# A change to a kernel

A Trainium2 kernel in Tile. Each change is traced through the code before it is run; then its result is given, and at the end why.

## The kernel

This version passes the check below. Parts that the changes do not touch are left out, as marked.

~~~python
from contextlib import ExitStack
import concourse.bass as bass
import concourse.tile as tile
from concourse import mybir
from concourse.masks import make_identity
from concourse._compat import with_exitstack
F32 = mybir.dt.float32
BF16 = mybir.dt.bfloat16
I32 = mybir.dt.int32
AF = mybir.ActivationFunctionType
OP = mybir.AluOpType
AX = mybir.AxisListType
PSUM = bass.MemoryType.PSUM
# ... lines 14 to 19 stand in the diff
    ctx: ExitStack,
    tc: tile.TileContext,
    x: bass.AP,
    src: bass.AP,
    dst: bass.AP,
    g0_W0: bass.AP,
    g0_b0: bass.AP,
    g0_W1: bass.AP,
    g0_b1: bass.AP,
    g0_W2: bass.AP,
    g0_b2: bass.AP,
    f0_gate_w: bass.AP,
    f0_gate_b: bass.AP,
    f0_w1: bass.AP,
    f0_b1: bass.AP,
    f0_w2: bass.AP,
    f0_b2: bass.AP,
    f0_gamma: bass.AP,
    f0_beta: bass.AP,
    g1_W: bass.AP,
    g1_Wl: bass.AP,
    g1_Wr: bass.AP,
    g1_b: bass.AP,
    f1_gate_w: bass.AP,
    f1_gate_b: bass.AP,
    f1_w1: bass.AP,
    f1_b1: bass.AP,
    f1_w2: bass.AP,
    f1_b2: bass.AP,
    out: bass.AP,
):
    nc = tc.nc
    N, D = x.shape
    (NE,) = src.shape
    NT = -(-N // P)
    NP = NT * P
    LAST = N - (NT - 1) * P
    DC = D // P
    EC = -(-NE // P)
    NBATCH = -(-EC // CB)
    ECP = NBATCH * CB
    BLK = [(s, min(512, NP - s)) for s in range(0, NP, 512)]
    KG = 5
    assert NT % KG == 0 and LAST < P and D == 256
    assert (NP + 1) * NP + CB * P < 1 << 24
# ... lines 65 to 83 stand in the diff
        t = pool.tile([P, n], F32, name=name)
# ... lines 85 to 113 stand in the diff
        nc.sync.dma_start(X[:, t0:t0 + 8, :],
                          x[t0 * P:(t0 + 8) * P, :].rearrange("(t p) d -> p t d", p=P))
    nc.sync.dma_start(X[:LAST, NT - 1, :], x[(NT - 1) * P:N, :])
    gconst = tc.tile_pool(name="gconst", bufs=1)
    gc = gconst.__enter__()
    gw, gb = [], []
    for i, (w, b) in enumerate(((g0_W0, g0_b0), (g0_W1, g0_b1), (g0_W2, g0_b2))):
        wt = gc.tile([P, DC, D], F32, name=f"g0w{i}")
# ... lines 122 to 127 stand in the diff
            tc.add_manual_dep(d.ins, e.ins.name, mybir.DependencyInfo(
                mybir.DependencyClass.Sync, mybir.DependencyReason.DATA), reason="cnt is written")
    with tc.tile_pool(name="edges", bufs=1) as ed, \
            tc.tile_pool(name="ework", bufs=2) as ew, \
            tc.tile_pool(name="ps_key", bufs=2, space=PSUM) as ps_key, \
            tc.tile_pool(name="ps_deg", bufs=1, space=PSUM) as ps_deg:
        idx_i = ed.tile([P, 2, ECP], I32, name="idx_i")
        nc.gpsimd.memset(idx_i, NP - 1)
        full = NE // EC
        for s, v in enumerate((src, dst)):
            nc.sync.dma_start(idx_i[:full, s, :EC],
                              v[0:full * EC].rearrange("(p c) -> p c", c=EC))
            if NE > full * EC:
                nc.sync.dma_start(idx_i[full:full + 1, s, :NE - full * EC],
                                  v[full * EC:NE].rearrange("(p c) -> p c", p=1))
        zero = ed.tile([P, NP], F32, name="zero")
        nc.vector.memset(zero, 0.0)
        wrote[:] = [nc.scalar.dma_start(
            cnt[k * P:(k + KG) * P, :].rearrange("(k p) n -> p k n", p=P),
            zero[:, None, :].to_broadcast([P, KG, NP])) for k in range(0, NT, KG)]
        wrote.append(nc.scalar.dma_start(cnt[NP:NP + 1, :], zero[0:1, :]))
        idx_f = ed.tile([P, 2, ECP], F32, name="idx_f")
        nc.vector.tensor_copy(idx_f, idx_i)
        key = ed.tile([P, ECP], F32, name="key")
        nc.vector.scalar_tensor_tensor(key, idx_f[:, 0, :], float(NP), idx_f[:, 1, :],
                                       op0=OP.mult, op1=OP.add)
        lo_i = ed.tile([P, 2, ECP], I32, name="lo_i")
        hi_i = ed.tile([P, 2, ECP], I32, name="hi_i")
        nc.vector.tensor_single_scalar(lo_i, idx_i, P - 1, op=OP.bitwise_and)
        nc.vector.tensor_single_scalar(hi_i, idx_i, 7, op=OP.logical_shift_right)
        lo = ed.tile([P, 2, ECP], BF16, name="lo")
        hi = ed.tile([P, 2, ECP], BF16, name="hi")
        nc.vector.tensor_copy(lo, lo_i)
        nc.vector.tensor_copy(hi, hi_i)
        io_i = ed.tile([P, P], I32, name="io_i")
        nc.gpsimd.iota(io_i, pattern=[[1, P]], base=0, channel_multiplier=0)
        io_b = ed.tile([P, P], BF16, name="io_b")
        nc.vector.tensor_copy(io_b, io_i)
        BIG = 2 * CB * P
        wt_i = ed.tile([P, (2 * CB - 1) * P], I32, name="wt_i")
        nc.gpsimd.iota(wt_i, pattern=[[1, (2 * CB - 1) * P]], base=-(CB - 1) * P,
                       channel_multiplier=-1)
        weight = ed.tile([P, (2 * CB - 1) * P], F32, name="weight")
        nc.vector.tensor_scalar(weight, wt_i, 0.0, float(1 - BIG), op0=OP.is_lt, op1=OP.mult)
        nc.vector.tensor_scalar(weight, weight, float(BIG), None, op0=OP.add)
        dump_i = ed.tile([P, CB], I32, name="dump_i")
        nc.gpsimd.iota(dump_i, pattern=[[P, CB]], base=DUMP, channel_multiplier=1)
# ... lines 175 to 177 left out
        for b in range(NBATCH):
            c0 = b * CB
            krow = ps_key.tile([P, CB, P], F32, name="krow")
            for c in range(CB):
                nc.tensor.transpose(krow[:, c, :], key[:, c0 + c:c0 + c + 1].to_broadcast([P, P]), ident)
            s = ew.tile([P, CB], F32, name="eqs")
            for c in range(CB):
                junk = ew.tile([P, CB * P], BF16, name="junk")
                w0 = (CB - 1 - c) * P
                nc.vector.scalar_tensor_tensor(
                    junk, krow.rearrange("p c q -> p (c q)"), key[:, c0 + c:c0 + c + 1],
                    weight[:, w0:w0 + CB * P], op0=OP.is_equal, op1=OP.mult, accum_out=s[:, c:c + 1])
            s_i = ew.tile([P, CB], I32, name="s_i")
            nc.vector.tensor_copy(s_i, s)
            nc.vector.tensor_single_scalar(s_i, s_i, BIG - 1, op=OP.bitwise_and)
            again = ew.tile([P, CB], F32, name="again")
            nc.vector.tensor_scalar(again, s_i, 1.0, None, op0=OP.min)
            n_eq = ew.tile([P, CB], F32, name="n_eq", bufs=3)
            nc.vector.tensor_scalar(n_eq, s, 1.0 / BIG, None, op0=OP.mult)
            off = ew.tile([P, CB], F32, name="off")
            nc.vector.tensor_sub(off, dump, key[:, c0:c0 + CB])
            nc.vector.tensor_mul(off, off, again)
            at = ew.tile([P, CB], I32, name="at", bufs=3)
            nc.vector.tensor_tensor(at, off, key[:, c0:c0 + CB], op=OP.add)
            sent = []
            for c in range(CB):
                d = nc.gpsimd.indirect_dma_start(
                    out=cnt_flat, out_offset=bass.IndirectOffsetOnAxis(ap=at[:, c:c + 1], axis=0),
                    in_=n_eq[:, c:c + 1], in_offset=None, compute_op=OP.add)
                for e in sent:
                    tc.declare_no_dep(d.ins, e.ins, reason="edges of a batch go to different places")
                behind(d)
                sent.append(d)
            wrote[:] = sent
            for s in range(2):
                oh_lo = ew.tile([P, CB, P], BF16, name="oh_lo")
                nc.vector.tensor_tensor(
                    oh_lo, io_b[:, None, :].to_broadcast([P, CB, P]),
                    lo[:, s, c0:c0 + CB][:, :, None].to_broadcast([P, CB, P]), op=OP.is_equal)
                oh_hi = ew.tile([P, CB, NT], BF16, name="oh_hi")
                nc.vector.tensor_tensor(
                    oh_hi, io_b[:, None, :NT].to_broadcast([P, CB, NT]),
                    hi[:, s, c0:c0 + CB][:, :, None].to_broadcast([P, CB, NT]), op=OP.is_equal)
                for c in range(CB):
                    nc.tensor.matmul(deg[s], oh_lo[:, c, :], oh_hi[:, c, :],
                                     start=(b == 0 and c == 0),
                                     stop=(b == NBATCH - 1 and c == CB - 1))
        for s, n in enumerate((ns, nd)):
# ... lines 226 to 248 stand in the diff
                            nc.tensor.matmul(agg[f][:, :w], hin[:, kg + k, f * P:(f + 1) * P], a[:, k, :],
                                             start=(kg + k == 0), stop=(kg + k == NT - 1))
                aT = gp.tile([P, DC, 512], F32, name="aT")
                nc.vector.tensor_copy(aT[:, 0, :w], agg[0][:, :w])
                nc.scalar.copy(aT[:, 1, :w], agg[1][:, :w])
                for u in range(w // P):
                    t = s0 // P + u
                    po = ps_gout.tile([P, D], F32, name="gout")
                    for f in range(DC):
                        nc.tensor.matmul(po, aT[:, f, u * P:(u + 1) * P], gw[layer][:, f, :],
                                         start=(f == 0), stop=(f == DC - 1))
                    y = gp.tile([P, D], F32, name="gy", bufs=3)
# ... lines 261 to 269 stand in the diff
            pt = ps.tile([P, DC, P], F32, name="misc", tag="misc", bufs=2)
            for f in range(DC):
                nc.tensor.transpose(pt[:, f, :], H[:, t, f * P:(f + 1) * P], ident)
            if t % 2:
# ... lines 274 to 396 stand in the diff
        nc.sync.dma_start(wlr[0:NH, :], g1_Wl)
        nc.sync.dma_start(wlr[NH:2 * NH, :], g1_Wr)
        flat = HA.rearrange("p t d -> p (t d)")
        xT = flat[:OD, 0:NP]
        xa = flat[:, NP:NP + NT * (OD + 1)].rearrange("p (t o) -> p t o", o=OD + 1)
        er = g1.tile([P, NT, NH], F32, name="er")
        er02 = g1.tile([P, NT, NH], F32, name="er02")
        wlrT = g1.tile([OD, 2 * NH], F32, name="wlrT")
        wlb = g1.tile([OD, NH, P], F32, name="wlb")
        with tc.tile_pool(name="ps_pre", bufs=2, space=PSUM) as ps:
            transposed(HA, ps)
            pw = ps.tile([OD, 2 * NH], F32, name="pw", bufs=1)
            nc.tensor.transpose(pw, wlr, ident[:2 * NH, :2 * NH])
            nc.vector.tensor_copy(wlrT, pw)
            nc.vector.tensor_copy(wlb, wlrT[:, 0:NH, None].to_broadcast([OD, NH, P]))
            nc.vector.memset(xa[:, :, OD:OD + 1], 1.0)
            for s0, w in BLK:
                px = ps.tile([OD, 512], F32, name="px")
                for f in range(DC):
                    nc.tensor.matmul(px[:, :w], wg[:, f, :], hT[:, f, s0:s0 + w],
                                     start=(f == 0), stop=(f == DC - 1))
                nc.scalar.copy(xT[:, s0:s0 + w], px[:, :w])
            pe = ps.tile([P, NT, NH], F32, name="pe", bufs=1)
            for t in range(NT):
                px = ps.tile([P, OD], F32, name="px", tag="px")
                for f in range(DC):
                    nc.tensor.matmul(px, hT[:, f, t * P:(t + 1) * P], wg[:, f, :],
                                     start=(f == 0), stop=(f == DC - 1))
                nc.vector.tensor_copy(xa[:, t, 0:OD], px)
                nc.tensor.matmul(pe[:, t, :], xT[:, t * P:(t + 1) * P], wlrT[:, NH:2 * NH],
                                 start=True, stop=True)
            nc.vector.tensor_copy(er, pe)
            nc.vector.tensor_scalar(er02, er, 0.2, None, op0=OP.mult)
# ... lines 430 to 435 stand in the diff
                for h in range(NH):
                    pl = ps_gm.tile([P, 512], F32, name="pl", tag="gm")
                    nc.tensor.matmul(pl[:, :w], wlb[:, h, :], xT[:, s0:s0 + w], start=True, stop=True)
# ... lines 439 to 445 stand in the diff
                        pc = ps_cnt.tile([P, w], F32, name="pc", tag="pc")
                        for i in range(ns_):
                            nc.tensor.transpose(pc[:, i * P:(i + 1) * P], a[:, i, k * P:(k + 1) * P], ident)
                        e1 = gp.tile([P, NH, w], F32, name="e1", tag="e1", bufs=3)
                        e2 = gp.tile([P, NH, w], F32, name="e2", tag="e2")
                        for h in range(NH):
                            nc.scalar.activation(e1[:, h, :], elb[:, h, :], AF.Exp, bias=er[:, t, h:h + 1])
                            nc.scalar.activation(e2[:, h, :], elb[:, h, :], AF.Exp,
                                                 bias=er02[:, t, h:h + 1], scale=0.2)
                        nc.vector.tensor_tensor(e1, e1, e2, op=OP.max)
                        nc.vector.scalar_tensor_tensor(e1, e1, FLT_MAX, pc[:, None, :].to_broadcast([P, NH, w]),
                                                       op0=OP.min, op1=OP.mult)
                        for h in range(NH):
                            nc.tensor.matmul(att[h][:, :w], xa[:, t, :], e1[:, h, :],
                                             start=(t == 0), stop=(t == NT - 1))
                oT = gp.tile([OD + 1, NH, 512], F32, name="oT", bufs=1)
                for h in range(NH):
                    if h % 2:
                        nc.vector.tensor_copy(oT[:, h, :w], att[h][:, :w])
                    else:
                        nc.scalar.copy(oT[:, h, :w], att[h][:, :w])
                for i in range(ns_):
                    t = s0 // P + i
                    po = ps_gm.tile([P, NH, OD + 1], F32, name="po", tag="gm")
                    for h in range(NH):
                        nc.tensor.transpose(po[:, h, :], oT[:, h, i * P:(i + 1) * P],
                                            ident[:OD + 1, :OD + 1])
                    rs = gp.tile([P, NH], F32, name="rs")
                    nc.vector.tensor_scalar(rs, po[:, :, OD], 1e-12, None, op0=OP.max)
                    nc.vector.reciprocal(rs, rs)
                    g = gp.tile([P, NH, OD], F32, name="g")
                    nc.vector.tensor_tensor(g, po[:, :, 0:OD], rs[:, :, None].to_broadcast([P, NH, OD]),
                                            op=OP.mult)
                    nc.vector.tensor_tensor(g, g, gbias[:, None, :].to_broadcast([P, NH, OD]), op=OP.add)
                    gm = gp.tile([P, NH, OD], F32, name="gmin")
                    nc.vector.tensor_scalar(gm, g, 0.0, None, op0=OP.min)
                    nc.scalar.activation(gm, gm, AF.Exp)
# ... lines 483 to 510 stand in the diff
        'L1_ffn_gate_w', 'L1_ffn_gate_b', 'L1_ffn_W1', 'L1_ffn_b1', 'L1_ffn_W2', 'L1_ffn_b2']
def kernel(**inputs):
    import numpy as _np
    import concourse.bacc as _bacc
    from concourse.bass_utils import run_bass_kernel_spmd as _run
    nc = _bacc.Bacc("TRN2", target_bir_lowering=False, num_devices=1)
    arrays, args = {}, []
    for name in _INS:
        a = _np.ascontiguousarray(inputs[name])
        arrays[f"in_{name}_dram"] = a
        args.append(nc.dram_tensor(f"in_{name}_dram", a.shape, mybir.dt.from_np(a.dtype), kind="ExternalInput").ap())
    args.append(nc.dram_tensor("out_0_dram", tuple(inputs["x"].shape), F32, kind="ExternalOutput").ap())
    with tile.TileContext(nc) as tc:
        kernel_body(tc, *args)
    r = _run(nc, [arrays], core_ids=[0])
    return r.results[0]["out_0_dram"]
~~~

## The check

Each version is built for the chip and then run in the instruction-level simulator with its race detector on. The run must end, and the outputs must be finite and agree with the reference within bounds. A version can fail by a data race, a semaphore race, a deadlock, NaN or inf, wrong values, a read of memory that it has not written, or a refusal by the build. The simulator fills memory that was never written with NaN and refuses most reads of bytes that still belong to an earlier tile. Tile gives a tile its slot at its first write; tiles of one tag take their slots in the order in which the code first writes them, while other ready work may be reordered; a deadlock over slots is found when the kernel is built.

## Change 1, to the kernel above

~~~diff
--- before.py
+++ after.py
@@ -14,6 +14,7 @@
 DRAM = bass.MemoryType.DRAM
 P = 128
 CB = 8
+DM = 264
 FLT_MAX = 3.4028234663852886e38
 @with_exitstack
 def kernel_body(
@@ -65,19 +66,18 @@
     consts = ctx.enter_context(tc.tile_pool(name="consts", bufs=1))
     state = ctx.enter_context(tc.tile_pool(name="state", bufs=1))
     small = ctx.enter_context(tc.tile_pool(name="small", bufs=2))
-    loads = ctx.enter_context(tc.tile_pool(name="loads", bufs=4))
-    wpool = ctx.enter_context(tc.tile_pool(name="wpool", bufs=2))
     dram = ctx.enter_context(tc.tile_pool(name="dram", bufs=1, space=DRAM))
     cnt = dram.tile([NP + 1, NP], F32, name="cnt")
     cnt_flat = cnt.rearrange("r (c u) -> (r c) u", u=1)
     DUMP = NP * NP
+    assert NT * P == NP and DM > D + 4
     ident = consts.tile([P, P], F32, name="ident")
     make_identity(nc, ident)
     X = state.tile([P, NT, D], F32, name="X")
-    HA = state.tile([P, NT, D], F32, name="HA")
-    HB = state.tile([P, NT * D], F32, name="HB")
-    HBn = HB.rearrange("p (t d) -> p t d", d=D)
-    hT = HB.rearrange("p (c n) -> p c n", c=DC)
+    HA = state.tile([P, NT, DM], F32, name="HA")
+    HB = state.tile([P, NT * DM], F32, name="HB")
+    HBn = HB.rearrange("p (t d) -> p t d", d=DM)
+    hT = HB[:, :DC * NP].rearrange("p (c n) -> p c n", c=DC)
     ns = consts.tile([P, NT], F32, name="ns")
     nd = consts.tile([P, NT], F32, name="nd")
     def row_bcast(v, n, name, pool=consts):
@@ -85,29 +85,29 @@
         nc.sync.dma_start(t, bass.AP(tensor=v.tensor, offset=v.offset, ap=[[0, P], [1, n]]))
         return t
     def rsqrt(o, v, n):
-        s = small.tile([P, n], F32, name="rs_s")
+        s = small.tile([P, n], F32, name="rs_s", tag="rs_s")
         nc.scalar.activation(s, v, AF.Sqrt)
-        r = small.tile([P, n], F32, name="rs_r")
+        r = small.tile([P, n], F32, name="rs_r", tag="rs_r")
         nc.vector.reciprocal(r, s)
-        q = small.tile([P, n], F32, name="rs_q")
+        q = small.tile([P, n], F32, name="rs_q", tag="rs_q")
         nc.vector.tensor_mul(q, r, r)
         nc.vector.tensor_mul(q, q, v)
         nc.vector.tensor_scalar(q, q, -0.5, 1.5, op0=OP.mult, op1=OP.add)
         nc.vector.tensor_mul(o, r, q)
-    def moments(S):
-        mv = small.tile([P, NT, 2], F32, name="mv")
-        for t in range(NT):
+    def moments(S, t0=0, n=NT):
+        mv = small.tile([P, n, 2], F32, name="mv", tag="mv")
+        for i in range(n):
             st = small.tile([P, 6], F32, name="bnst", bufs=3)
-            nc.vector.bn_stats(st, S[:, t, :])
-            nc.vector.bn_aggr(mv[:, t, :], st)
-        v = small.tile([P, NT], F32, name="ve")
+            nc.vector.bn_stats(st, S[:, t0 + i, :D])
+            nc.vector.bn_aggr(mv[:, i, :], st)
+        v = small.tile([P, n], F32, name="ve", tag="ve")
         nc.vector.tensor_scalar(v, mv[:, :, 1], 1e-5, None, op0=OP.add)
-        r = small.tile([P, NT], F32, name="rstd")
-        rsqrt(r, v, NT)
+        r = small.tile([P, n], F32, name="rstd", tag="rstd")
+        rsqrt(r, v, n)
         return mv, r
-    def normalise(o, S, mv, r):
-        for t in range(NT):
-            nc.vector.tensor_scalar(o[:, t, :], S[:, t, :], mv[:, t, 0:1], r[:, t:t + 1],
+    def normalise(o, S, mv, r, t0=0, n=NT):
+        for i in range(n):
+            nc.vector.tensor_scalar(o[:, t0 + i, :D], S[:, t0 + i, :D], mv[:, i, 0:1], r[:, i:i + 1],
                                     op0=OP.subtract, op1=OP.mult)
     nc.vector.memset(X[:, NT - 1, :], 0.0)
     for t0 in range(0, NT - 1, 8):
@@ -122,6 +122,263 @@
         nc.sync.dma_start(wt, w.rearrange("(c p) f -> p c f", p=P))
         gw.append(wt)
         gb.append(row_bcast(b, D, f"g0b{i}", gc))
+    iota_i = consts.tile([P, P], I32, name="iota_i")
+    nc.gpsimd.iota(iota_i, pattern=[[1, P]], base=0, channel_multiplier=0)
+    iota_r = consts.tile([P, P], F32, name="iota_r")
+    nc.vector.tensor_copy(iota_r, iota_i)
+    part_i = consts.tile([P, 1], I32, name="part_i")
+    nc.gpsimd.iota(part_i, pattern=[[1, 1]], base=0, channel_multiplier=1)
+    part = consts.tile([P, 1], F32, name="part")
+    nc.vector.tensor_copy(part, part_i)
+    before = consts.tile([P, P], BF16, name="before")
+    nc.vector.tensor_scalar(before, iota_r, part, None, op0=OP.is_gt)
+    ones = consts.tile([P, P], BF16, name="ones")
+    nc.vector.memset(ones, 1.0)
+    ones_f = consts.tile([P, P], F32, name="ones_f")
+    nc.vector.memset(ones_f, 1.0)
+    part_b = consts.tile([P, P], F32, name="part_b")
+    nc.vector.tensor_copy(part_b, part.to_broadcast([P, P]))
+    real = consts.tile([P, 1], F32, name="real")
+    nc.vector.tensor_scalar(real, part, float(LAST), None, op0=OP.is_lt)
+    unreal = consts.tile([P, 1], F32, name="unreal")
+    nc.vector.tensor_scalar(unreal, part, float(LAST), None, op0=OP.is_ge)
+    tok2 = consts.tile([P, NT], F32, name="tok2")
+    nc.vector.tensor_scalar(tok2, iota_r[:, :NT], 2.0 * P, None, op0=OP.mult)
+    nc.vector.scalar_tensor_tensor(tok2, part.to_broadcast([P, NT]), 2.0, tok2, op0=OP.mult, op1=OP.add)
+    blank = consts.tile([P, DM], F32, name="blank")
+    nc.vector.memset(blank, 0.0)
+    nc.vector.tensor_scalar(blank[:, D:D + 1], part, float(2 * NP), None, op0=OP.add)
+    nc.vector.memset(blank[:, D + 1:D + 2], -1.0)
+    nc.vector.memset(blank[:, D + 4:D + 5], 1.0)
+    class Router:
+        def __init__(self, name, gate_w, gate_b, E, softmax, pool):
+            self.name, self.E, self.softmax = name, E, softmax
+            self.Q = E * NT + 3
+            self.TT = -(-2 * N // P) + E
+            self.rows = dram.tile([self.Q * P, DM], F32, name=f"rows_{name}")
+            self.res = dram.tile([2 * NP + self.TT * P, D], F32, name=f"res_{name}")
+            self.fills = []
+            v = self.rows.rearrange("(q p) m -> p q m", p=P)
+            for q in range(0, self.Q, 25):
+                n = min(25, self.Q - q)
+                self.fills.append(nc.scalar.dma_start(v[:, q:q + n, :],
+                                                      blank[:, None, :].to_broadcast([P, n, DM])))
+            self.sent = []
+            self.gwt = pool.tile([P, DC, E], F32, name=f"gw_{name}")
+            nc.sync.dma_start(self.gwt, gate_w.rearrange("(c p) e -> p c e", p=P))
+            self.gbt = row_bcast(gate_b, E, f"gb_{name}", pool)
+            self.cw = pool.tile([P, NT, E], F32, name=f"cw_{name}")
+            self.seen = pool.tile([P, NT + 1, E], BF16, name=f"seen_{name}")
+            nc.vector.memset(self.seen[:, 0, :], 0.0)
+            self.at0 = pool.tile([P, E], F32, name=f"at0_{name}")
+            nc.vector.tensor_scalar(self.at0, iota_r[:, :E], float(NP), None, op0=OP.mult)
+            self.neg = pool.tile([P, E], F32, name=f"neg_{name}")
+            nc.vector.tensor_scalar(self.neg, iota_r[:, :E], float(-E), None, op0=OP.add)
+        def route(self, H, t0, U, work, psum):
+            E, nm = self.E, self.name
+            def wt(name, shape, dt=F32):
+                return work.tile(shape, dt, name=f"{name}_{nm}", tag=f"{name}_{nm}")
+            def bc(v):
+                return v[:, :, None].to_broadcast([P, U, E])
+            hb = wt("hb", [P, DC, U * P])
+            for u in range(U):
+                pt = psum([P, DC, P])
+                for f in range(DC):
+                    nc.tensor.transpose(pt[:, f, :], H[:, t0 + u, f * P:(f + 1) * P], ident)
+                nc.scalar.copy(hb[:, :, u * P:(u + 1) * P], pt)
+            pg = psum([P, U, E])
+            for u in range(U):
+                for f in range(DC):
+                    nc.tensor.matmul(pg[:, u, :], hb[:, f, u * P:(u + 1) * P], self.gwt[:, f, :],
+                                     start=(f == 0), stop=(f == DC - 1))
+            lg = wt("lg", [P, U, E])
+            nc.vector.tensor_tensor(lg, pg, self.gbt[:, None, :].to_broadcast([P, U, E]), op=OP.add)
+            if self.softmax:
+                m = wt("lmax", [P, U])
+                nc.vector.tensor_reduce(m, lg, axis=AX.X, op=OP.max)
+                nc.vector.tensor_tensor(lg, lg, bc(m), op=OP.subtract)
+                nc.scalar.activation(lg, lg, AF.Exp)
+                sm = wt("lsum", [P, U])
+                nc.vector.tensor_reduce(sm, lg, axis=AX.X, op=OP.add)
+                nc.vector.reciprocal(sm, sm)
+                nc.vector.tensor_tensor(lg, lg, bc(sm), op=OP.mult)
+            nb = self.neg[:, None, :].to_broadcast([P, U, E])
+            hots, tops, firsts = [], [], []
+            cur = lg
+            for i in range(2):
+                m = wt(f"top{i}", [P, U])
+                nc.vector.tensor_reduce(m, cur, axis=AX.X, op=OP.max)
+                eq = wt(f"eq{i}", [P, U, E])
+                nc.vector.tensor_tensor(eq, cur, bc(m), op=OP.is_equal)
+                nc.vector.tensor_tensor(eq, eq, nb, op=OP.mult)
+                first = wt(f"first{i}", [P, U])
+                nc.vector.tensor_reduce(first, eq, axis=AX.X, op=OP.min)
+                oh = wt(f"oh{i}", [P, U, E])
+                nc.vector.tensor_tensor(oh, nb, bc(first), op=OP.is_equal)
+                hots.append(oh)
+                tops.append(m)
+                firsts.append(first)
+                if i == 0:
+                    rest = wt("rest", [P, U, E])
+                    nc.vector.scalar_tensor_tensor(rest, oh, -2.0 if self.softmax else -3e38, lg,
+                                                   op0=OP.mult, op1=OP.add)
+                    cur = rest
+            meta = H[:, t0:t0 + U, D:DM]
+            nc.vector.tensor_copy(meta[:, :, 0], tok2[:, t0:t0 + U])
+            nc.vector.tensor_scalar(meta[:, :, 1], firsts[1], float(E), None, op0=OP.add)
+            if self.softmax:
+                nc.vector.tensor_copy(meta[:, :, 2], tops[0])
+                nc.vector.tensor_copy(meta[:, :, 3], tops[1])
+            else:
+                ex = wt("ex", [P, U])
+                nc.vector.tensor_sub(ex, tops[1], tops[0])
+                nc.scalar.activation(ex, ex, AF.Exp)
+                p1 = wt("p1", [P, U])
+                nc.vector.tensor_scalar(p1, ex, 1.0, None, op0=OP.add)
+                nc.vector.reciprocal(meta[:, :, 2], p1)
+                nc.vector.tensor_mul(meta[:, :, 3], ex, meta[:, :, 2])
+            nc.vector.memset(meta[:, :, 4:], 0.0)
+            cw = self.cw[:, t0:t0 + U, :]
+            w2 = wt("w2", [P, U, E])
+            nc.vector.tensor_tensor(cw, hots[0], bc(meta[:, :, 2]), op=OP.mult)
+            nc.vector.tensor_tensor(w2, hots[1], bc(meta[:, :, 3]), op=OP.mult)
+            nc.vector.tensor_tensor(cw, cw, w2, op=OP.add)
+            both = wt("both", [P, U, E], BF16)
+            nc.vector.tensor_tensor(both, hots[0], hots[1], op=OP.add)
+            end = t0 + U == NT
+            if end:
+                nc.vector.tensor_scalar(both[:, U - 1, :], both[:, U - 1, :], real, None, op0=OP.mult)
+            for u in range(U):
+                nc.vector.tensor_tensor(self.seen[:, t0 + u + 1, :], self.seen[:, t0 + u, :], both[:, u, :],
+                                        op=OP.add)
+            pr = psum([P, U, E])
+            nc.tensor.matmul(pr, before, both, start=True, stop=False)
+            nc.tensor.matmul(pr, ones, self.seen[:, t0:t0 + U, :], start=False, stop=True)
+            row = wt("row", [P, U, E])
+            nc.vector.tensor_tensor(row, pr, self.at0[:, None, :].to_broadcast([P, U, E]), op=OP.add)
+            for i in range(2):
+                at = wt(f"at{i}", [P, U])
+                nc.vector.tensor_tensor(hots[i], hots[i], row, op=OP.mult)
+                nc.vector.tensor_reduce(at, hots[i], axis=AX.X, op=OP.add)
+                if end:
+                    off = wt(f"off{i}", [P, 1])
+                    nc.vector.tensor_scalar(off, part, float((E * NT + 1 + i) * P), unreal, op0=OP.add, op1=OP.mult)
+                    nc.vector.scalar_tensor_tensor(at[:, U - 1:U], at[:, U - 1:U], real, off,
+                                                   op0=OP.mult, op1=OP.add)
+                at_i = wt(f"at_i{i}", [P, U], I32)
+                nc.vector.tensor_copy(at_i, at)
+                for u in range(U):
+                    d = nc.gpsimd.indirect_dma_start(
+                        out=self.rows, out_offset=bass.IndirectOffsetOnAxis(ap=at_i[:, u:u + 1], axis=0),
+                        in_=H[:, t0 + u, :], in_offset=None)
+                    for e in self.sent:
+                        tc.declare_no_dep(d.ins, e.ins, reason="every token has rows of its own")
+                    self.sent.append(d)
+        def plan(self, b1, pool, psum):
+            E, TT = self.E, self.TT
+            pn = psum([E + 1, 1])
+            nc.tensor.matmul(pn[:E, :], self.seen[:, NT, :], ones[:, 0:1], start=True, stop=True)
+            n_i = pool.tile([E, 1], I32, name="n_i")
+            nc.vector.tensor_copy(n_i, pn[:E, :])
+            nc.vector.tensor_single_scalar(n_i, n_i, P - 1, op=OP.add)
+            nc.vector.tensor_single_scalar(n_i, n_i, 7, op=OP.logical_shift_right)
+            tiles = pool.tile([E, 1], BF16, name="tiles")
+            nc.vector.tensor_copy(tiles, n_i)
+            ps_ = psum([E + 1, 1])
+            nc.tensor.matmul(ps_, before[:E, :E + 1], tiles, start=True, stop=True)
+            s0 = pool.tile([E + 1, 1], F32, name="s0")
+            nc.vector.tensor_copy(s0, ps_)
+            s1 = pool.tile([E + 1, 1], F32, name="s1")
+            nc.vector.memset(s1, 1e6)
+            nc.vector.tensor_tensor(s1[:E, :], s0[:E, :], tiles, op=OP.add)
+            mine = pool.tile([E + 1, TT], F32, name="mine")
+            nc.vector.tensor_scalar(mine, iota_r[:E + 1, :TT], s0, None, op0=OP.is_ge)
+            nc.vector.scalar_tensor_tensor(mine, iota_r[:E + 1, :TT], s1, mine, op0=OP.is_lt, op1=OP.mult)
+            base = pool.tile([E + 1, 1], F32, name="base")
+            nc.vector.scalar_tensor_tensor(base, part[:E + 1, :], float(NT), s0, op0=OP.mult, op1=OP.subtract)
+            place = pool.tile([E + 1, TT], F32, name="place")
+            nc.vector.scalar_tensor_tensor(place, iota_r[:E + 1, :TT], base, mine, op0=OP.add, op1=OP.mult)
+            pe = psum([P, 2, TT])
+            nc.tensor.matmul(pe[:, 0, :], part_b[:E, :], mine[:E, :], start=True, stop=True)
+            nc.tensor.matmul(pe[:, 1, :], ones_f[:E + 1, :], place, start=True, stop=True)
+            self.ebc = pool.tile([P, TT], F32, name="ebc")
+            nc.vector.tensor_copy(self.ebc, pe[:, 0, :])
+            self.where = pool.tile([1, 2, TT], I32, name="where")
+            nc.vector.tensor_copy(self.where[:, 0, :], pe[0:1, 0, :])
+            nc.vector.tensor_scalar(self.where[:, 1, :], pe[0:1, 1, :], float(E * NT), None, op0=OP.min)
+            F = b1.shape[1]
+            FC = F // P
+            b1t = pool.tile([E, F], F32, name="b1t")
+            nc.sync.dma_start(b1t, b1)
+            self.b1s = pool.tile([P, FC, TT], F32, name="b1s")
+            pb = psum([P, FC, TT])
+            for c in range(FC):
+                nc.tensor.matmul(pb[:, c, :], b1t[:, c * P:(c + 1) * P], mine[:E, :], start=True, stop=True)
+            nc.vector.tensor_copy(self.b1s, pb)
+        def experts(self, w1, w2, b2, func, base, pool, psum, psy):
+            E, TT, F = self.E, self.TT, w1.shape[2]
+            FC = F // P
+            rows3 = self.rows.rearrange("(q p) m -> q p m", p=P)
+            b2t = pool.tile([E, D], F32, name="b2t")
+            nc.sync.dma_start(b2t, b2)
+            self.done = []
+            for j in range(TT):
+                e = nc.sync.value_load(self.where[0:1, 0, j:j + 1], min_val=0, max_val=E - 1)
+                q = nc.sync.value_load(self.where[0:1, 1, j:j + 1], min_val=0, max_val=self.Q - 1)
+                xs = pool.tile([P, DM], F32, name="xs", bufs=4)
+                nc.sync.dma_start(xs, rows3[bass.ds(q, 1), :, :].rearrange("o p m -> p (o m)"))
+                w1t = pool.tile([P, DC, F], F32, name="w1t", bufs=3)
+                nc.sync.dma_start(w1t, w1[bass.ds(e, 1), :, :].rearrange("o (c p) f -> p (o c) f", p=P))
+                w2t = pool.tile([P, FC, D], F32, name="w2t", bufs=3)
+                nc.sync.dma_start(w2t, w2[bass.ds(e, 1), :, :].rearrange("o (c p) d -> p (o c) d", p=P))
+                pt = psum([P, DC, P])
+                for f in range(DC):
+                    nc.tensor.transpose(pt[:, f, :], xs[:, f * P:(f + 1) * P], ident)
+                xsT = pool.tile([P, DC, P], F32, name="xsT", bufs=3)
+                nc.vector.tensor_copy(xsT, pt)
+                ph = psy([P, FC, P], "ph")
+                for c in range(FC):
+                    for f in range(DC):
+                        nc.tensor.matmul(ph[:, c, :], w1t[:, f, c * P:(c + 1) * P], xsT[:, f, :],
+                                         start=(f == 0), stop=(f == DC - 1))
+                hid = pool.tile([P, FC, P], F32, name="hid", bufs=3)
+                for c in range(FC):
+                    nc.scalar.activation(hid[:, c, :], ph[:, c, :], func, bias=self.b1s[:, c, j:j + 1])
+                py = psy([P, D], "py")
+                for c in range(FC):
+                    nc.tensor.matmul(py, hid[:, c, :], w2t[:, c, :], start=(c == 0), stop=(c == FC - 1))
+                m = [xs[:, D + i:D + i + 1] for i in range(5)]
+                ej = self.ebc[:, j:j + 1]
+                second = pool.tile([P, 1], F32, name="second", bufs=3)
+                nc.vector.tensor_scalar(second, m[1], ej, None, op0=OP.is_equal)
+                to = pool.tile([P, 1], F32, name="to", bufs=3)
+                nc.vector.scalar_tensor_tensor(to, m[4], float(P * j), m[0], op0=OP.mult, op1=OP.add)
+                to_i = pool.tile([P, 1], I32, name="to_i", bufs=3)
+                nc.vector.tensor_tensor(to_i, to, second, op=OP.add)
+                g = pool.tile([P, 1], F32, name="g", bufs=3)
+                nc.vector.tensor_scalar(g, m[1], ej, m[2], op0=OP.not_equal, op1=OP.mult)
+                nc.vector.scalar_tensor_tensor(g, second, m[3], g, op0=OP.mult, op1=OP.add)
+                y = pool.tile([P, D], F32, name="y", bufs=3)
+                nc.vector.tensor_scalar(y, py, g, None, op0=OP.mult)
+                d = nc.gpsimd.indirect_dma_start(
+                    out=self.res, out_offset=bass.IndirectOffsetOnAxis(ap=to_i, axis=0), in_=y, in_offset=None)
+                for o in self.done:
+                    tc.declare_no_dep(d.ins, o.ins, reason="every row has a place of its own")
+                self.done.append(d)
+                if j < NT:
+                    pc = psum([E, P])
+                    nc.tensor.transpose(pc, self.cw[:, j, :], ident)
+                    cT = pool.tile([E, P], F32, name="cT", bufs=3)
+                    nc.scalar.copy(cT, pc)
+                    pi = psum([P, D])
+                    nc.tensor.matmul(pi, cT, b2t, start=True, stop=True)
+                    nc.vector.tensor_tensor(base[:, j, :D], base[:, j, :D], pi, op=OP.add)
+        def results(self, base, t, pool):
+            n = LAST if t == NT - 1 else P
+            r = pool.tile([P, 2, D], F32, name="r", bufs=4)
+            nc.sync.dma_start(r[:n], self.res[2 * P * t:2 * (P * t + n), :].rearrange("(p k) d -> p k d", k=2))
+            for k in range(2):
+                nc.vector.tensor_tensor(base[:n, t, :D], base[:n, t, :D], r[:n, k, :], op=OP.add)
     wrote = []
     def behind(d):
         for e in wrote:
@@ -226,23 +483,29 @@
             g = small.tile([P, NT], F32, name="degs")
             nc.vector.tensor_scalar(g, deg[s], 1.0, None, op0=OP.max)
             rsqrt(n, g, NT)
+    R0 = Router("m0", f0_gate_w, f0_gate_b, f0_gate_w.shape[1], False, consts)
+    R1 = Router("m1", f1_gate_w, f1_gate_b, f1_gate_w.shape[1], True, consts)
     mv, r = moments(X)
     rn = small.tile([P, NT], F32, name="rn")
     nc.vector.tensor_mul(rn, r, ns)
     normalise(HA, X, mv, rn)
-    def load_cnt(ap, shape):
+    def load_cnt(loads, ap, shape):
         t = loads.tile(shape, F32, name="cload", tag="cload")
         behind(nc.sync.dma_start(t, ap))
         return t
     with tc.tile_pool(name="gcn", bufs=2) as gp, \
+            tc.tile_pool(name="gloads", bufs=4) as loads, \
             tc.tile_pool(name="ps_agg", bufs=2, space=PSUM) as ps_agg, \
-            tc.tile_pool(name="ps_gout", bufs=3, space=PSUM) as ps_gout:
+            tc.tile_pool(name="ps_gout", bufs=2, space=PSUM) as ps_gout, \
+            tc.tile_pool(name="ps_gmisc", bufs=2, space=PSUM) as ps_gmisc:
+        def misc(shape):
+            return ps_gmisc.tile(shape, F32, name="misc", tag="misc")
         for layer in range(3):
-            hin, hout = ((HA, HBn), (HBn, HA), (HA, X))[layer]
+            hin, hout = ((HA, HBn), (HBn, HA), (HA, None))[layer]
             for s0, w in BLK:
                 agg = [ps_agg.tile([P, 512], F32, name=f"agg{f}") for f in range(DC)]
                 for kg in range(0, NT, KG):
-                    a = load_cnt(cnt[kg * P:(kg + KG) * P, s0:s0 + w].rearrange("(k p) n -> p k n", p=P),
+                    a = load_cnt(loads, cnt[kg * P:(kg + KG) * P, s0:s0 + w].rearrange("(k p) n -> p k n", p=P),
                                  [P, KG, w])
                     for k in range(KG):
                         for f in range(DC):
@@ -261,9 +524,13 @@
                     nc.vector.scalar_tensor_tensor(y, po, nd[:, t:t + 1], gb[layer],
                                                    op0=OP.mult, op1=OP.add)
                     if layer < 2:
-                        nc.scalar.activation(hout[:, t, :], y, AF.Relu, scale=ns[:, t:t + 1])
+                        nc.scalar.activation(hout[:, t, :D], y, AF.Relu, scale=ns[:, t:t + 1])
                     else:
                         nc.vector.tensor_add(X[:, t, :], X[:, t, :], y)
+                if layer == 2:
+                    mv, r = moments(X, s0 // P, w // P)
+                    normalise(HBn, X, mv, r, s0 // P, w // P)
+                    R0.route(HBn, s0 // P, w // P, gp, misc)
     gconst.__exit__(None, None, None)
     def transposed(H, ps):
         for t in range(NT):
@@ -274,123 +541,31 @@
                 nc.vector.tensor_copy(hT[:, :, t * P:(t + 1) * P], pt)
             else:
                 nc.scalar.copy(hT[:, :, t * P:(t + 1) * P], pt)
-    def logits_of(gate_w, gate_b, E, pool, ps):
-        gwt = pool.tile([P, DC, E], F32, name="gate_w")
-        nc.sync.dma_start(gwt, gate_w.rearrange("(c p) e -> p c e", p=P))
-        gbt = pool.tile([P, E], F32, name="gate_b")
-        nc.sync.dma_start(gbt, bass.AP(tensor=gate_b.tensor, offset=gate_b.offset, ap=[[0, P], [1, E]]))
-        pg = ps.tile([P, NT, E], F32, name="misc", tag="misc", bufs=2)
-        for t in range(NT):
-            for f in range(DC):
-                nc.tensor.matmul(pg[:, t, :], hT[:, f, t * P:(t + 1) * P], gwt[:, f, :],
-                                 start=(f == 0), stop=(f == DC - 1))
-        lg = pool.tile([P, NT, E], F32, name="logits")
-        nc.vector.tensor_tensor(lg, pg, gbt[:, None, :].to_broadcast([P, NT, E]), op=OP.add)
-        return lg
-    def bc(v, E):
-        return v[:, :, None].to_broadcast([P, NT, E])
-    def top2(v, E, drop, pool):
-        io = pool.tile([P, E], I32, name="io_e")
-        nc.gpsimd.iota(io, pattern=[[1, E]], base=-E, channel_multiplier=0)
-        iof = pool.tile([P, E], F32, name="iof")
-        nc.vector.tensor_copy(iof, io)
-        iob = iof[:, None, :].to_broadcast([P, NT, E])
-        hots, tops = [], []
-        cur = v
-        for i in range(2):
-            m = pool.tile([P, NT], F32, name=f"top{i}")
-            nc.vector.tensor_reduce(m, cur, axis=AX.X, op=OP.max)
-            eq = pool.tile([P, NT, E], F32, name=f"eq{i}")
-            nc.vector.tensor_tensor(eq, cur, bc(m, E), op=OP.is_equal)
-            nc.vector.tensor_tensor(eq, eq, iob, op=OP.mult)
-            first = pool.tile([P, NT], F32, name=f"first{i}")
-            nc.vector.tensor_reduce(first, eq, axis=AX.X, op=OP.min)
-            oh = pool.tile([P, NT, E], F32, name=f"oh{i}")
-            nc.vector.tensor_tensor(oh, iob, bc(first, E), op=OP.is_equal)
-            hots.append(oh)
-            tops.append(m)
-            if i == 0:
-                rest = pool.tile([P, NT, E], F32, name="rest")
-                nc.vector.scalar_tensor_tensor(rest, oh, -drop, v, op0=OP.mult, op1=OP.add)
-                cur = rest
-        return hots, tops
-    def experts(w1, b1, w2, b2, func, cw, base, acc, pool, ps, done=None):
-        E, _, F = w1.shape
-        FC = F // P
-        b1r = pool.tile([E * FC, P], F32, name="b1r")
-        nc.sync.dma_start(b1r, b1.rearrange("e (c p) -> (e c) p", p=P))
-        pb = ps.tile([P, E * FC], F32, name="misc", tag="misc", bufs=2)
-        nc.tensor.transpose(pb, b1r, ident[:E * FC, :E * FC])
-        b1T = pool.tile([P, E * FC], F32, name="b1T")
-        nc.vector.tensor_copy(b1T, pb)
-        b2t = pool.tile([E, D], F32, name="b2t")
-        nc.sync.dma_start(b2t, b2)
-        for t in range(NT):
-            pc = ps.tile([E, P], F32, name="misc", tag="misc", bufs=2)
-            nc.tensor.transpose(pc, cw[:, t, :], ident)
-            cT = pool.tile([E, P], F32, name="cT", bufs=2)
-            nc.scalar.copy(cT, pc)
-            pi = ps.tile([P, D], F32, name="py", bufs=3)
-            nc.tensor.matmul(pi, cT, b2t, start=True, stop=True)
-            nc.vector.tensor_tensor(acc[:, t, :], pi, base[:, t, :], op=OP.add)
-        for e in range(E):
-            w1t = wpool.tile([P, DC, F], F32, name="w1t")
-            nc.sync.dma_start(w1t, w1[e].rearrange("(c p) f -> p c f", p=P))
-            w2t = wpool.tile([P, FC, D], F32, name="w2t")
-            nc.sync.dma_start(w2t, w2[e].rearrange("(c p) d -> p c d", p=P))
-            for s0, w in BLK:
-                hid = pool.tile([P, FC, 512], F32, name="hid", bufs=2)
-                for c in range(FC):
-                    ph = ps.tile([P, 512], F32, name="ph", bufs=3)
-                    for f in range(DC):
-                        nc.tensor.matmul(ph[:, :w], w1t[:, f, c * P:(c + 1) * P], hT[:, f, s0:s0 + w],
-                                         start=(f == 0), stop=(f == DC - 1))
-                    nc.scalar.activation(hid[:, c, :w], ph[:, :w], func,
-                                         bias=b1T[:, e * FC + c:e * FC + c + 1])
-                for u in range(w // P):
-                    t = s0 // P + u
-                    py = ps.tile([P, D], F32, name="py", bufs=3)
-                    for c in range(FC):
-                        nc.tensor.matmul(py, hid[:, c, u * P:(u + 1) * P], w2t[:, c, :],
-                                         start=(c == 0), stop=(c == FC - 1))
-                    nc.vector.scalar_tensor_tensor(acc[:, t, :], py, cw[:, t, e:e + 1], acc[:, t, :],
-                                                   op0=OP.mult, op1=OP.add)
-                    if done is not None and e == E - 1:
-                        done(t)
     gamma = row_bcast(f0_gamma, D, "gamma")
     beta = row_bcast(f0_beta, D, "beta")
-    mv, r = moments(X)
-    normalise(HA, X, mv, r)
     with tc.tile_pool(name="moe0", bufs=1) as mp, tc.tile_pool(name="ps_moe0", bufs=2, space=PSUM) as ps:
-        transposed(HA, ps)
-        E = f0_gate_w.shape[1]
-        lg = logits_of(f0_gate_w, f0_gate_b, E, mp, ps)
-        (oh1, oh2), (m1, m2) = top2(lg, E, 3e38, mp)
-        ex = mp.tile([P, NT], F32, name="ex")
-        nc.vector.tensor_sub(ex, m2, m1)
-        nc.scalar.activation(ex, ex, AF.Exp)
-        p1 = mp.tile([P, NT], F32, name="p1")
-        nc.vector.tensor_scalar(p1, ex, 1.0, None, op0=OP.add)
-        nc.vector.reciprocal(p1, p1)
-        p2 = mp.tile([P, NT], F32, name="p2")
-        nc.vector.tensor_mul(p2, ex, p1)
-        cw = mp.tile([P, NT, E], F32, name="cw")
-        nc.vector.tensor_tensor(cw, oh1, bc(p1, E), op=OP.mult)
-        nc.vector.tensor_tensor(oh2, oh2, bc(p2, E), op=OP.mult)
-        nc.vector.tensor_tensor(cw, cw, oh2, op=OP.add)
-        experts(f0_w1, f0_b1, f0_w2, f0_b2, AF.Relu, cw, HA, HA, mp, ps)
-        mv, r = moments(HA)
-        normalise(HA, HA, mv, r)
-        for t in range(NT):
-            nc.vector.tensor_mul(HA[:, t, :], HA[:, t, :], gamma)
-            nc.vector.tensor_add(HA[:, t, :], HA[:, t, :], beta)
-            nc.vector.tensor_add(X[:, t, :], X[:, t, :], HA[:, t, :])
-    mv, r = moments(X)
-    normalise(HA, X, mv, r)
+        def misc0(shape):
+            return ps.tile(shape, F32, name="misc", tag="misc", bufs=3)
+        def big0(shape, name):
+            return ps.tile(shape, F32, name=name, tag=name, bufs=2)
+        R0.plan(f0_b1, mp, misc0)
+        R0.experts(f0_w1, f0_w2, f0_b2, AF.Relu, HBn, mp, misc0, big0)
+        for t0 in range(0, NT, KG):
+            for t in range(t0, t0 + KG):
+                R0.results(HBn, t, mp)
+            mv, r = moments(HBn, t0, KG)
+            normalise(HBn, HBn, mv, r, t0, KG)
+            for t in range(t0, t0 + KG):
+                nc.vector.tensor_mul(HBn[:, t, :D], HBn[:, t, :D], gamma)
+                nc.vector.tensor_add(HBn[:, t, :D], HBn[:, t, :D], beta)
+                nc.vector.tensor_add(X[:, t, :], X[:, t, :], HBn[:, t, :D])
+            mv, r = moments(X, t0, KG)
+            normalise(HA, X, mv, r, t0, KG)
     OD = g1_W.shape[1]
     NH = g1_Wl.shape[0]
     gbias = row_bcast(g1_b, OD, "gbias")
-    with tc.tile_pool(name="gat", bufs=2) as gp, tc.tile_pool(name="gat1", bufs=1) as g1:
+    with tc.tile_pool(name="gat", bufs=2) as gp, tc.tile_pool(name="gat1", bufs=1) as g1, \
+            tc.tile_pool(name="aloads", bufs=3) as loads:
         wg = g1.tile([P, DC, OD], F32, name="wg")
         nc.sync.dma_start(wg, g1_W.rearrange("(c p) o -> p c o", p=P))
         wlr = g1.tile([2 * NH, OD], F32, name="wlr")
@@ -430,6 +605,8 @@
         with tc.tile_pool(name="ps_att", bufs=1, space=PSUM) as ps_att, \
                 tc.tile_pool(name="ps_cnt", bufs=2, space=PSUM) as ps_cnt, \
                 tc.tile_pool(name="ps_gm", bufs=2, space=PSUM) as ps_gm:
+            def gmisc(shape):
+                return ps_gm.tile(shape, F32, name="misc", tag="gm")
             for s0, w in BLK:
                 ns_ = w // P
                 elb = gp.tile([P, NH, w], F32, name="elb", tag="elb", bufs=1)
@@ -439,7 +616,7 @@
                     nc.scalar.copy(elb[:, h, :], pl[:, :w])
                 att = [ps_att.tile([OD + 1, 512], F32, name=f"att{h}") for h in range(NH)]
                 for kg in range(0, NT, KG):
-                    a = load_cnt(cnt[s0:s0 + w, kg * P:(kg + KG) * P].rearrange("(i p) n -> p i n", p=P),
+                    a = load_cnt(loads, cnt[s0:s0 + w, kg * P:(kg + KG) * P].rearrange("(i p) n -> p i n", p=P),
                                  [P, ns_, KG * P])
                     for k in range(KG):
                         t = kg + k
@@ -483,28 +660,20 @@
                     nc.vector.scalar_tensor_tensor(g, g, 0.0, gm, op0=OP.max, op1=OP.add)
                     nc.vector.scalar_tensor_tensor(X[:, t, :], g.rearrange("p h o -> p (h o)"), -1.0,
                                                    X[:, t, :], op0=OP.add, op1=OP.add)
-    mv, r = moments(X)
-    normalise(HA, X, mv, r)
+                mv, r = moments(X, s0 // P, ns_)
+                normalise(HBn, X, mv, r, s0 // P, ns_)
+                R1.route(HBn, s0 // P, ns_, gp, gmisc)
     with tc.tile_pool(name="moe1", bufs=1) as mp, tc.tile_pool(name="ps_moe1", bufs=2, space=PSUM) as ps:
-        transposed(HA, ps)
-        E = f1_gate_w.shape[1]
-        lg = logits_of(f1_gate_w, f1_gate_b, E, mp, ps)
-        m = mp.tile([P, NT], F32, name="lmax")
-        nc.vector.tensor_reduce(m, lg, axis=AX.X, op=OP.max)
-        nc.vector.tensor_tensor(lg, lg, bc(m, E), op=OP.subtract)
-        nc.scalar.activation(lg, lg, AF.Exp)
-        sm = mp.tile([P, NT], F32, name="lsum")
-        nc.vector.tensor_reduce(sm, lg, axis=AX.X, op=OP.add)
-        nc.vector.reciprocal(sm, sm)
-        nc.vector.tensor_tensor(lg, lg, bc(sm, E), op=OP.mult)
-        (oh1, oh2), _ = top2(lg, E, 2.0, mp)
-        cw = mp.tile([P, NT, E], F32, name="cw")
-        nc.vector.tensor_tensor(cw, oh1, oh2, op=OP.add)
-        nc.vector.tensor_tensor(cw, cw, lg, op=OP.mult)
-        def store(t):
+        def misc1(shape):
+            return ps.tile(shape, F32, name="misc", tag="misc", bufs=3)
+        def big1(shape, name):
+            return ps.tile(shape, F32, name=name, tag=name, bufs=2)
+        R1.plan(f1_b1, mp, misc1)
+        R1.experts(f1_w1, f1_w2, f1_b2, AF.Gelu, X, mp, misc1, big1)
+        for t in range(NT):
+            R1.results(X, t, mp)
             n = LAST if t == NT - 1 else P
             nc.sync.dma_start(out[t * P:t * P + n, :], X[:n, t, :])
-        experts(f1_w1, f1_b1, f1_w2, f1_b2, AF.Gelu, cw, X, X, mp, ps, store)
 _INS = ['x', 'src', 'dst', 'L0_gnn_W0', 'L0_gnn_b0', 'L0_gnn_W1', 'L0_gnn_b1', 'L0_gnn_W2', 'L0_gnn_b2',
         'L0_ffn_gate_w', 'L0_ffn_gate_b', 'L0_ffn_w1', 'L0_ffn_b1', 'L0_ffn_w2', 'L0_ffn_b2',
         'L0_ffn_gamma', 'L0_ffn_beta', 'L1_gnn_W', 'L1_gnn_Wl', 'L1_gnn_Wr', 'L1_gnn_b',
~~~

### Trace

1. Hunks in order.
- `DM = 264`: row width with 8 metadata columns.
- `loads` and `wpool` leave the outer scope; `HA` and `HB` widen to `DM`; `hT` becomes `HB[:, :DC * NP]`.
- `rsqrt`, `moments` and `normalise` take a range `t0, n` and explicit tags.
- New constants and class `Router`: DRAM tiles `rows` and `res`, indirect scatters, `value_load` with dynamic DMAs, PSUM through callbacks.
- `R0` and `R1` are built; pool `gloads`; `ps_gout` 3 to 2; new `ps_gmisc`.
- Layer 2 normalises into `HBn` and routes per block.
- Dense experts are replaced by `plan`, `experts`, `results`.
- Pool `aloads`, bufs 3.
- `gmisc` shares tag `gm`.
- `load_cnt` takes the pool.
- GAT normalises into `HBn` and routes; moe1 is sparse, then stores.

2. Sizes. N is not printed. The X load runs in groups of 8 over NT-1 tiles, and `NT % 5 == 0`, so NT is 25, 65, and so on. `(NP + 1) * NP < 1 << 24` needs NP below 4096, hence NT = 25 and NP = 3200. `BLK` has six blocks of 512 and one of 128, so U = 4, last U = 1. TT = 49 + E or 50 + E. E and F are not printed.

3. PSUM banks. GCN: `agg0`, `agg1` at 2 each, `gout` 2, `misc` 2, total 8; `[P, 2, 128]` fp32 is 1 KiB. moe: `misc` 3, `ph` 2, `py` 2; with F up to 512, `ph` is at most 2 KiB, total 7. `pb` is FC·TT·4 bytes, under 1 KiB for FC = 4. GAT adds no tag. In `ph` each group c closes before c+1 starts, so no open sum loses its bits. All of this fits if F ≤ 512.

4. SBUF. X is 25,600 B; HA and HB are 26,400 B each. `gloads` takes the 40 KiB that `loads` held. `aloads` is 3 × 4 × 640 × 4 = 30,720 B, less than before, and `wpool` is gone. The router adds `hb`, 2 × 4 KiB, and small tiles. The moe pools no longer sit beside `loads`. Growth is small.

5. Pool order: does `consts` still take tiles while `gconst` is open? The passing code opened `gconst` the same way, but R0 and R1 tiles are new there. How the builder places these, the Trainium skill does not say.

6. Unwritten columns. GCN reads `hin[..., f*P:(f+1)*P]`, columns below 256 only. The scatter reads `H[:, t0 + u, :]`, all 264: `normalise` writes `:D`, the `meta` lines write columns 0 to 3, and `memset(meta[:, :, 4:])` the rest. In GAT, `flat` covers HA linearly; `xT` and `xa` are written before being read, and 3200 + 25·(OD+1) stays below 6600 for OD = 64. Every read has a writer.

7. Aliasing of `HB`. Layer 2 reads HA and writes `HBn`, whose last reader was layer 1. In moe0, `normalise(HA, X, ...)` fills HA before `transposed(HA, ps)` overwrites `hT`, and `HBn` has by then been added to X. In GAT, `hT` is read only in `ps_pre`; the block loop reads `xT`, `xa`, `er`. So `normalise(HBn, X, ...)` there destroys nothing live. These are tile accesses that Tile tracks.

8. Ranks. `before[p, j] = j > p`, so `matmul(pr, before, both)` counts earlier partitions in the tile; `ones` against `seen[:, t0+u]` adds earlier tiles. `seen` holds at most 25 per entry, exact in bf16. A token picks an expert once, so the rank stays below N ≤ NP and row `e*NP + rank` is unique. Padding partitions are masked in `both`; their targets are blocks E·NT+1 and E·NT+2, inside Q = E·NT+3. Block E·NT stays blank. Indices are unique.

9. `plan`. For counts 700, 0, 300: tiles 6, 0, 3; `s0` = 0, 6, 6, 9; `s1` = 6, 6, 9, 1e6. Trip j = 0 gives place 0. Trip j = 7 gives e = 2 and place 7 + 50 − 6 = 51, the second block of expert 2. For j past the total, row E gives E·NT + j − s0, clamped to the blank block, with e = 0. The tile total is at most 2N/128 + E ≤ TT. The fp32-to-int copies carry whole numbers. The `scalar_tensor_tensor` with pointer `s1` has all inputs at partition 0.

10. `experts` destinations. A real row goes to `2*token + second`. A blank row has m0 = 2NP + p, m4 = 1, m1 = −1, so `to` = 2NP + 128j + p, below 2NP + TT·P, with g = 0. Both rows of each real token are written, and `results` reads only `2*(P*t+n)` rows, so no padding row of `res` is read. `tensor_scalar(g, m[1], ej, m[2], ...)` uses two fp32 pointers, one dtype as required.

11. Values. The b2 term is added through `cw` for j < NT, and TT > NT covers all 25 tiles. The base in moe0 is `HBn`, the normalised h; its scatters finish reading it before the add, a tracked hazard. Is `cw` the same as before? Softmax: tops[1] is the second probability, since `rest` only lowers the first. It matches. In moe1 the base is X, as in the old call.

12. DRAM ordering. For `cnt` the passing code adds `behind(d)` by hand, yet it also calls `declare_no_dep` between scatters, which suggests that Tile sees those writes to a DRAM tile. For `rows` and `res` no manual edge exists: `self.fills` is never used. Question: is a read ordered behind all scatters? Each scatter names the whole tensor and is exempted from all earlier ones. If Tile keeps only the latest writer, the read of `rows3` waits on the last scatter alone, and later scatters need not wait on the fills. The Trainium skill, DMA: Bandwidth & Descriptors, states that two DMAs on one queue are not ordered in completion. The passing code keeps `wrote[:] = sent` and makes each load wait for all eight scatters, which suggests the automatic edges may not suffice, or may be merely backed up. The fills also come from the scalar queue in several pieces. The tracker's lines are not printed.

13. Registers and instructions. Each `experts` call makes about 2·TT, over 110, `value_load` calls on the sync engine. They depend only on `where`, while their DMAs wait on slots (`xs` 4, `w1t` 3). If the scheduler issues the ready loads early, all those registers are live at once. The register count is something the Trainium skill does not say. Also new: `matmul(pr, before, both)` with 3-D operands, and `nc.vector.reciprocal(meta[:, :, 2], p1)` in fp32. The bf16 output of `tensor_tensor(self.seen..., op=OP.add)` is an elementwise add, not a reduction.

14. Slots. `pt`, `pg`, `pr` are each consumed before two more are allocated; `pn`, `ps_`, `pe`, `pb` likewise. `xs` is released by the vector lines of its own trip. `mv` and `r` rotate per block. No cycle forms.

15. Weighing. No printed line gives a certain fault in values, bounds or slots. Two risks remain: register pressure from the freely movable `value_load` calls, met at build time, and missing manual edges on `rows` and `res`, met at run time. The register loads are all ready the moment `where` is written, with nothing holding them back, and the build comes first. The forecast is a refusal by the build, with a race second and a pass a real possibility.

Verdict before the run: the build refuses it (chance of passing: 36 in 100).

### Result

The version passed the check. It also gave the right result on a Trainium2 chip.

## Why change 1 passed

A near version read memory that it had not written, or went out of bounds:

~~~text
RuntimeError: Attempt to read data for sbuf tensor HB_74 (id: 9) accessed memory that's partially uninitialized
~~~

From that version to this one:

~~~diff
--- before.py
+++ after.py
@@ -224,5 +224,5 @@
                                                    op0=OP.mult, op1=OP.add)
                     cur = rest
-            meta = H[:, t0:t0 + U, D:D + 5]
+            meta = H[:, t0:t0 + U, D:DM]
             nc.vector.tensor_copy(meta[:, :, 0], tok2[:, t0:t0 + U])
             nc.vector.tensor_scalar(meta[:, :, 1], firsts[1], float(E), None, op0=OP.add)
@@ -238,5 +238,5 @@
                 nc.vector.reciprocal(meta[:, :, 2], p1)
                 nc.vector.tensor_mul(meta[:, :, 3], ex, meta[:, :, 2])
-            nc.vector.memset(meta[:, :, 4], 0.0)
+            nc.vector.memset(meta[:, :, 4:], 0.0)
             cw = self.cw[:, t0:t0 + U, :]
             w2 = wt("w2", [P, U, E])
@@ -263,5 +263,5 @@
                 if end:
                     off = wt(f"off{i}", [P, 1])
-                    nc.vector.tensor_scalar(off, part, float((E * NT + i) * P), unreal, op0=OP.add, op1=OP.mult)
+                    nc.vector.tensor_scalar(off, part, float((E * NT + 1 + i) * P), unreal, op0=OP.add, op1=OP.mult)
                     nc.vector.scalar_tensor_tensor(at[:, U - 1:U], at[:, U - 1:U], real, off,
                                                    op0=OP.mult, op1=OP.add)
@@ -306,5 +306,5 @@
             self.where = pool.tile([1, 2, TT], I32, name="where")
             nc.vector.tensor_copy(self.where[:, 0, :], pe[0:1, 0, :])
-            nc.vector.tensor_scalar(self.where[:, 1, :], pe[0:1, 1, :], float(self.Q - 1), None, op0=OP.min)
+            nc.vector.tensor_scalar(self.where[:, 1, :], pe[0:1, 1, :], float(E * NT), None, op0=OP.min)
             F = b1.shape[1]
             FC = F // P
~~~

The most exposed new read is the scatter in `route`: `in_=H[:, t0 + u, :]`, with `H` = `HBn`, moves all `DM = 264` columns of a row. At the first `R0.route`, `HB` has been written only by `hout[:, t, :D]`, `normalise(HBn, X, ...)` (columns 0 to 255) and the `meta` lines; `hT` is filled later. In the passing version `meta = H[:, t0:t0 + U, D:DM]` spans columns 256 to 263. Four lines write 256 to 259, and `nc.vector.memset(meta[:, :, 4:], 0.0)` writes 260 to 263, so every byte that the scatter reads has a writer.

The near version had `D:D + 5` and `memset(meta[:, :, 4], 0.0)`. Columns 261 to 263, 12 bytes a row, stayed unwritten, and the run stopped: "sbuf tensor HB_74 (id: 9) accessed memory that's partially uninitialized". The message names the tensor, not the instruction; the scatter is the first printed line that reads those columns. The other two hunks change only row numbers in `rows` and touch no byte of `HB`.

The rule comes from the check and the message: a DMA's read of a whole SBUF row must cover written bytes only, used later or not. `experts` consumes only `range(5)` of the metadata, so the gap may be harmless on a chip (not run). This version's own chip run gave the right result.

The trace in hindsight. Step 6 closed the real risk correctly. Step 15 went wrong: it conceded "No printed line gives a certain fault", then forecast a refusal from "The register loads are all ready the moment `where` is written, with nothing holding them back". That assumed early issue of every `value_load` and a register limit that step 13 admitted it did not have. The printed code shows short uses: `e` and `q` feed only the three `nc.sync.dma_start` lines of their own trip. Step 13's "over 110" also rests on E, which is not printed; 2·TT is 98 + 2E or 100 + 2E. Step 3's "under 1 KiB" for `pb` rests on E too, since it needs TT below 64. Step 1 is loose as well: `rsqrt` gains only tags and `normalise` only the range.

Step 12's race rested on a guess, "If Tile keeps only the latest writer". The `declare_no_dep` loops exempt scatter against scatter only, never against the fills or the reads of `rows3` and `res`. The race detector reported nothing on this version. With steps 6 to 11 and 14 closed, a pass was the supported forecast.

To carry over. When rows are widened with metadata or padding columns and a DMA moves the whole row, list a writer for every column, unused ones included, before the first such DMA. When every traced access closes, do not rank a guessed builder limit above the pass.
